# Splitting the attention phase's V, residual and x_mid transfers into column pieces with a semaphore each, and rescheduling them and the LoRA-down loads on the sync queue

A Trainium2 kernel in raw Bass, reviewed for correctness before it was run.

## The reference

~~~python
import numpy as np
import jax
import jax.numpy as jnp
def _softmax(x, axis=-1):
    return jax.nn.softmax(x, axis=axis)
def _gelu(x):
    return jax.nn.gelu(x, approximate=True)
def _silu(x):
    return jax.nn.silu(x)
def _sigmoid(x):
    return jax.nn.sigmoid(x)
def _layernorm(x, axis=-1, eps=1e-05):
    m = jnp.mean(x, axis=axis, keepdims=True)
    v = jnp.var(x, axis=axis, keepdims=True)
    return (x - m) / jnp.sqrt(v + eps)
def _scatter_add(tgt, idx, src, axis=0):
    return tgt.at[idx].add(src)
def _segment_sum(src, seg, n):
    return jax.ops.segment_sum(src, seg, n)
kernel_name = 'mk_flamingo_gated_d1_seqx_r4_c9df8a'
def setup_inputs(seed: int=0):
    np.random.seed(seed)
    _w = jnp.asarray
    def _rec_inputs():
        import jax
        import jax.numpy as jnp
        _rk = jax.random.key(seed)
        x = 7.22e-05 + 1 * jax.random.normal(jax.random.fold_in(_rk, 1), (16, 128, 1024), jnp.float32)
        _lenS = 128 - jax.random.randint(jax.random.fold_in(_rk, 7), (16,), 0, max(1, 128 // 4) + 1, jnp.int32)
        _lenS2 = 128 - jax.random.randint(jax.random.fold_in(_rk, 8), (16,), 0, max(1, 128 // 4) + 1, jnp.int32)
        _ctx_4096P = jax.random.normal(jax.random.fold_in(_rk, 11), (16, 16, 1024), jnp.float32)
        _ctx_4096c = jax.random.dirichlet(jax.random.fold_in(_rk, 511), 0.3 * jnp.ones((16,), jnp.float32), (16, 128))
        _ctx_4096t = jnp.einsum('bsk,bkd->bsd', _ctx_4096c, _ctx_4096P)
        _ctx_4096t = _ctx_4096t * jax.lax.rsqrt(jnp.mean(jnp.square(_ctx_4096t)) + 1e-12) * 0.953939
        ctx_4096 = 4.13588e-05 + 0.999923 * (_ctx_4096t + 0.3 * jax.random.normal(jax.random.fold_in(_rk, 611), (16, 128, 1024), jnp.float32))
        _g = jax.random.normal(jax.random.fold_in(_rk, 9001), (2, 1), jnp.float32)
        _g = jnp.sign(_g) * jnp.maximum(jnp.abs(_g), 1.0) + (_g == 0) * 1.0
        g_xattn = _g[0]
        g_ffn = _g[1]
        return (x, ctx_4096, g_xattn, g_ffn)
    x, ctx_4096, g_xattn, g_ffn = _rec_inputs()
    def _L0_xattn_setup():
        import jax, jax.numpy as jnp
        import numpy as np
        import math
        D_MODEL = 256
        NHEAD = 16
        MAX_SUP = 4
        DK = D_MODEL // NHEAD
        DM = D_MODEL * MAX_SUP
        B, S = (2, 256)
        key = jax.random.key(seed)
        ks = jax.random.split(key, 12)
        std = 0.02
        inp = {'q': jax.random.normal(ks[0], (B, S, DM), jnp.float32), 'k': jax.random.normal(ks[1], (B, S, DM), jnp.float32), 'v': jax.random.normal(ks[2], (B, S, DM), jnp.float32), 'Wq': jax.random.normal(ks[3], (DM, DM), jnp.float32) * std, 'bq': jnp.zeros((DM,), jnp.float32), 'Wk': jax.random.normal(ks[4], (DM, DM), jnp.float32) * std, 'bk': jnp.zeros((DM,), jnp.float32), 'Wv': jax.random.normal(ks[5], (DM, DM), jnp.float32) * std, 'bv': jnp.zeros((DM,), jnp.float32), 'interference': jax.random.normal(ks[6], (NHEAD, MAX_SUP, MAX_SUP), jnp.float32), 'amp': jnp.ones((1,), jnp.float32), 'Wo': jax.random.normal(ks[7], (DM, DM), jnp.float32) * std, 'bo': jnp.zeros((DM,), jnp.float32)}
        return inp
    _L0_xattn_all = _L0_xattn_setup()
    _L0_xattn_in = {k: v for k, v in _L0_xattn_all.items() if k in ('Wq', 'bq', 'Wk', 'bk', 'Wv', 'bv', 'interference', 'amp', 'Wo', 'bo')}
    del _L0_xattn_all
    def _L0_ffn_setup():
        import jax, jax.numpy as jnp
        import numpy as np
        import math
        B, S, IN, OUT = (4, 512, 1024, 1024)
        E, R, K = (8, 64, 128)
        SCALE = 64.0 / 64.0
        MULTIPLIER = 1.0
        key = jax.random.key(seed)
        ks = jax.random.split(key, 6)
        return {'x': jax.random.normal(ks[0], (B, S, IN), jnp.float32), 'W_org': jax.random.normal(ks[1], (OUT, IN), jnp.float32) * 0.02, 'lora_down': jax.random.normal(ks[2], (E, IN, R), jnp.float32) * 0.02, 'lora_up': jax.random.normal(ks[3], (E, R, OUT), jnp.float32) * 0.02, 'lora_keys': jax.random.normal(ks[4], (E, K), jnp.float32), 'Wq': jax.random.normal(ks[5], (K, IN), jnp.float32) * 0.02}
    _L0_ffn_all = _L0_ffn_setup()
    _L0_ffn_in = {k: v for k, v in _L0_ffn_all.items() if k in ('W_org', 'lora_down', 'lora_up', 'lora_keys', 'Wq')}
    del _L0_ffn_all
    return {'x': x, 'ctx_4096': ctx_4096, 'g_xattn': g_xattn, 'g_ffn': g_ffn, 'L0_xattn_Wq': _L0_xattn_in['Wq'], 'L0_xattn_bq': _L0_xattn_in['bq'], 'L0_xattn_Wk': _L0_xattn_in['Wk'], 'L0_xattn_bk': _L0_xattn_in['bk'], 'L0_xattn_Wv': _L0_xattn_in['Wv'], 'L0_xattn_bv': _L0_xattn_in['bv'], 'L0_xattn_interference': _L0_xattn_in['interference'], 'L0_xattn_amp': _L0_xattn_in['amp'], 'L0_xattn_Wo': _L0_xattn_in['Wo'], 'L0_xattn_bo': _L0_xattn_in['bo'], 'L0_ffn_W_org': _L0_ffn_in['W_org'], 'L0_ffn_lora_down': _L0_ffn_in['lora_down'], 'L0_ffn_lora_up': _L0_ffn_in['lora_up'], 'L0_ffn_lora_keys': _L0_ffn_in['lora_keys'], 'L0_ffn_Wq': _L0_ffn_in['Wq']}
def reference(x, ctx_4096, g_xattn, g_ffn, L0_xattn_Wq, L0_xattn_bq, L0_xattn_Wk, L0_xattn_bk, L0_xattn_Wv, L0_xattn_bv, L0_xattn_interference, L0_xattn_amp, L0_xattn_Wo, L0_xattn_bo, L0_ffn_W_org, L0_ffn_lora_down, L0_ffn_lora_up, L0_ffn_lora_keys, L0_ffn_Wq):
    import jax
    import jax.numpy as jnp
    def _L0_xattn_ref(q, k, v, Wq, bq, Wk, bk, Wv, bv, interference, amp, Wo, bo):
        import jax, jax.numpy as jnp
        import numpy as np
        import math
        D_MODEL = 256
        NHEAD = 16
        MAX_SUP = 4
        DK = D_MODEL // NHEAD
        DM = D_MODEL * MAX_SUP
        B, S = (2, 256)
        b, s, dm = q.shape
        H, M = (interference.shape[0], interference.shape[1])
        dk = dm // (H * M)
        def proj(x, W, bias):
            y = x @ W.T + bias
            y = y.reshape(b, s, H, dk, M)
            return jnp.transpose(y, (0, 2, 1, 3, 4))
        qh = proj(q, Wq, bq)
        kh = proj(k, Wk, bk)
        vh = proj(v, Wv, bv)
        def interfere(x):
            return x + 0.1 * amp[0] * jnp.einsum('bhsdi,hij->bhsdj', x, interference)
        qh, kh, vh = (interfere(qh), interfere(kh), interfere(vh))
        scores = jnp.einsum('bhqdm,bhkdm->bhqkm', qh, kh) / math.sqrt(dk)
        weights = jax.nn.softmax(scores, axis=3)
        out = jnp.einsum('bhqkm,bhkdm->bhqdm', weights, vh)
        out = jnp.transpose(out, (0, 2, 1, 3, 4)).reshape(b, s, dm)
        return out @ Wo.T + bo
    def _L0_ffn_ref(x, W_org, lora_down, lora_up, lora_keys, Wq):
        import jax, jax.numpy as jnp
        import numpy as np
        import math
        B, S, IN, OUT = (4, 512, 1024, 1024)
        E, R, K = (8, 64, 128)
        SCALE = 64.0 / 64.0
        MULTIPLIER = 1.0
        base = jnp.einsum('bsi,oi->bso', x, W_org)
        q = jnp.einsum('bi,ki->bk', x.mean(axis=1), Wq)
        scores = jnp.einsum('bk,ek->be', q, lora_keys) / math.sqrt(K)
        coeffs = jax.nn.softmax(scores, axis=-1)
        h = jnp.einsum('bsi,eir->bser', x, lora_down)
        delta = jnp.einsum('be,bser,ero->bso', coeffs, h, lora_up)
        return base + delta * (SCALE * MULTIPLIER)
    x = x + jnp.tanh(g_xattn[0]) * _L0_xattn_ref(_layernorm(x, axis=-1), ctx_4096, ctx_4096, L0_xattn_Wq, L0_xattn_bq, L0_xattn_Wk, L0_xattn_bk, L0_xattn_Wv, L0_xattn_bv, L0_xattn_interference, L0_xattn_amp, L0_xattn_Wo, L0_xattn_bo)
    x = x + jnp.tanh(g_ffn[0]) * _L0_ffn_ref(_layernorm(x, axis=-1), L0_ffn_W_org, L0_ffn_lora_down, L0_ffn_lora_up, L0_ffn_lora_keys, L0_ffn_Wq)
    return x
_drawn_inputs = setup_inputs
def setup_inputs(seed=0):
    import zlib
    import numpy as np
    out = dict(_drawn_inputs(seed))
    spreads = {'L0_xattn_bq': (0.0, 0.8),
     'L0_xattn_bk': (0.0, 0.8),
     'L0_xattn_bv': (0.0, 0.1),
     'L0_xattn_bo': (0.0, 0.1)}
    factors = {'L0_ffn_lora_keys': 8.0, 'L0_ffn_Wq': 8.0}
    for name, (base, spread) in spreads.items():
        noise = np.random.default_rng([zlib.crc32(name.encode()), seed]).standard_normal(out[name].shape)
        drawn = base * np.exp(spread * noise) if base else spread * noise
        out[name] = jnp.asarray(drawn.astype(out[name].dtype))
    for name, factor in factors.items():
        out[name] = (out[name] * factor).astype(out[name].dtype)
    return out
~~~

## The kernel before

This version passed the check below.

Parts that the change does not touch are left out, as marked.

~~~python
from contextlib import ExitStack
import concourse.bass as bass
from concourse import mybir
F32 = mybir.dt.float32
F32R = mybir.dt.float32r
ALU = mybir.AluOpType
ACT = mybir.ActivationFunctionType
AX = mybir.AxisListType
P = 128
EPS = 1e-5
class Job:
    def __init__(self, pe, dve, act=None, reads=0, pe_wait=None, act_wait=None, dve_wait=None,
                 act_pre=None, dve_pre=None):
        self.pe, self.dve, self.act, self.reads = pe, dve, act, reads
        self.pe_wait, self.act_wait, self.dve_wait = pe_wait, act_wait, dve_wait
        self.act_pre, self.dve_pre = act_pre, dve_pre
class Line:
    def __init__(self, banks, filled, scaled, emptied):
        self.banks, self.jobs = banks, []
        self.filled, self.scaled, self.emptied = filled, scaled, emptied
    def add(self, job):
        self.jobs.append(job)
# ... lines 23 to 25 left out
    def wait_filled(self, eng, end):
        eng.wait_ge(self.filled, sum(1 for job in self.jobs[:end] if job.pe))
    def run_tensor(self, pe):
        ring = len(self.banks)
        for n, job in enumerate(self.jobs):
            need = max(n + 1 - ring, job.reads, 0)
            if job.pe:
                if need:
                    pe.wait_ge(self.emptied, need)
                if job.pe_wait:
                    job.pe_wait(pe)
                job.pe(self.bank(n)).then_inc(self.filled, 1)
    def run_scalar(self, act):
        for n, job in enumerate(self.jobs):
# ... lines 40 to 60 left out
def build(nc, x, ctx_cols, g_xattn, g_ffn, wq, wk, wv, biases, interference, amp, wo_rows, bo,
          w_org_rows, down_rows, lora_up, keys_cols, w_key, out):
    NB, S, D = x.shape
    _, NH, NM = interference.shape
    DK = D // (NH * NM)
    HM = NH * NM
    NE, R, _ = lora_up.shape
    NK = w_key.shape[0]
    T = NB * S
    KC = D // P
    GB = 4
    NG = NB // GB
    GT = GB * S
    HALF = 512
    LC = NE * R // P
    STACK = 3 * DK
    KROWS, QROWS = STACK + 2, STACK + 4
    ROWS = 2 * STACK + 2
    OCT = P // DK
    NOCT = HM // OCT
    PAIRS = HM // 2
# ... lines 82 to 84 left out
    k_rows = nc.dram_tensor("k_rows", (NB, NOCT, 2, KROWS, 4 * P), F32, kind="Internal").ap()
    q_rows = nc.dram_tensor("q_rows", (NB, NOCT, 2, QROWS, 4 * P), F32, kind="Internal").ap()
    v_pad = nc.dram_tensor("v_pad", (T, PAIRS * 2 * 32), F32, kind="Internal").ap()
    x_mid = nc.dram_tensor("x_mid", (T, D), F32, kind="Internal").ap()
    top = ExitStack()
    with top:
        def sem(name):
            return top.enter_context(nc.semaphore(name))
        def sb(name, shape, dt=F32, stack=top):
            return stack.enter_context(nc.sbuf_tensor(name, shape, dt))
# ... lines 95 to 100 left out
        banks = [top.enter_context(nc.psum_tensor(f"bank{i}", [P, HALF], F32)) for i in range(8)]
# ... lines 102 to 132 left out
        KQ = 6
# ... lines 134 to 149 left out
        NRAW = 3
# ... lines 151 to 153 left out
        with ExitStack() as st, nc.Block() as block:
# ... lines 155 to 174 left out
            @block.gpsimd
            def _(pool):
                pool.memset(ident[:], 0.0).then_inc(s_id, 1)
                pool.wait_ge(s_id, 1)
                pool.affine_select(out=ident[:], in_=ident[:], compare_op=ALU.not_equal, fill=1.0, base=0,
                                   pattern=[[-1, P]], channel_multiplier=1).then_inc(s_id, 1)
# ... lines 181 to 305 left out
        def run_phase(block, line, plan, stores_end=None):
# ... lines 307 to 312 left out
            @block.tensor
            def _(pe):
                line.run_tensor(pe)
            @block.scalar
# ... lines 317 to 323 left out
        with proj, ExitStack() as st, nc.Block() as block:
# ... lines 325 to 357 left out
            def ctx_jobs(b):
                tile, landed = load_input(b)
                for half in range(2):
# ... lines 361 to 368 left out
                    t_end[b] = line.add(Job(
                        None, lambda bank, lo=lo, hi=hi, cols=cols: split_lo(lo, tile[:, cols], hi),
                        act=lambda bank, hi=hi, cols=cols: split_hi(hi, tile[:, cols]), act_wait=free, dve_wait=landed))
            def x_norm(b, job):
                n = NB + b
# ... lines 374 to 379 left out
            def projection_job(weight_end, input_end, second_half, hi_in, lo_in, bias, scratch, c, g, lo_section):
# ... lines 381 to 401 left out
                def store(sp):
                    sp.wait_ge(line.emptied, end)
                    for section in range(3):
                        src = lo if section == lo_section else hi
                        for a in range(2):
                            sp.dma_start(
# ... lines 408 to 413 left out
            def k_job(g, c):
                last = t_end[g * GB + GB - 1]
                return projection_job(wk_end[c], last - 1, last if c == 0 else 0, cT_hi, cT_lo,
                                      bias_mixed[:, 0, c:c + 1], k_rows, c, g, 2)
            def q_job(g, c):
                return projection_job(wq_end, t_end[NB + g * GB + GB - 1], 0, *x_place(g), bias_mixed[:, 1, c:c + 1],
                                      q_rows, c, g, 1)
            def v_job(b, half):
                n = 2 * b + half
                slot, use = n % 2, n // 2
                gslot = b % GB
                cols = slice(half * HALF, (half + 1) * HALF)
                def pe_fn(bank):
                    return three_products(
                        bank[:], lambda k: (cT_hi[:, gslot, k, :], cT_lo[:, gslot, k, :]),
                        lambda k: (wv_hi[:, k, cols], wv_lo[:, k, cols]), range(KC))
                def empty(bank):
                    def by_head(ap):
                        return ap.rearrange("t (c a d p) -> t c p a d", a=2, d=DK, p=4)
                    out = v_out[slot][:].rearrange("t (c p) a d -> t c p a d", p=4)
                    for a in range(2):
                        last = nc.vector.tensor_tensor(out[:, :, :, a, a * DK:(a + 1) * DK],
                                                       by_head(bank[:])[:, :, :, a, :],
                                                       by_head(bv_row[:, cols])[:, :, :, a, :], ALU.add)
                    return last
                def stage_free(dve):
# ... lines 440 to 443 left out
                def store(sp):
                    sp.wait_ge(line.emptied, end)
                    width = PAIRS * 32
                    sp.dma_start(v_pad[b * P:(b + 1) * P, half * width:(half + 1) * width],
                                 v_out[slot][:].rearrange("p q a d -> p (q a d)")).then_inc(s_vst[slot], 16)
                plan.append((end + 0.6, store))
                return job
            def bias_jobs():
# ... lines 452 to 462 left out
                for half in range(2):
# ... lines 464 to 468 left out
                    line.add(Job(row, lambda bank, half=half: nc.vector.tensor_copy(
                        bv_row[:, half * HALF:(half + 1) * HALF], bank[:]), reads=end))
            wk_end = {}
            def wk_chunk(c):
# ... lines 473 to 489 left out
            for g in range(NG):
                for b in range(g * GB, (g + 1) * GB):
                    v_job(b, 0)
                    if g + 1 < NG:
                        v_job(b, 1)
                        ctx_jobs(b + GB)
                        continue
                    xb = b - g * GB
                    for c in (2 * xb, 2 * xb + 1):
                        wq_end = mixed_chunk(line, ring, wq, c, w0_hi, w0_lo, reads=mix_scaled)
                    v_job(b, 1)
                    x_norm(xb, line.jobs[-4])
                    x_jobs(xb)
                if g + 1 < NG:
                    for c in range(KC):
                        job = k_job(g + 1, c)
                        if g + 2 == NG and c == 0:
                            def scale_mix(dve):
                                line.wait_filled(dve, wv_end)
# ... lines 509 to 512 left out
            for g in range(NG):
                for c in range(KC):
# ... lines 515 to 522 left out
                    if (g, c) == (NG - 1, 0):
                        def even_rows(dve):
                            for i, value in enumerate((0.0, 1.0)):
                                dve.wait_ge(s_vst[i], 16 * NB)
                                dve.memset(v_out[i][:], value).then_inc(s_even, 1)
                        job.dve_pre = even_rows
# ... lines 529 to 538 left out
                    if (g, c) == (NG - 1, 1):
                        def zero_first(dve):
                            line.wait_filled(dve, t_end[2 * NB - 1])
                            dve.memset(first_q[:].bitcast(F32), 0.0).then_inc(s_cleared, 1)
                        job.dve_pre = zero_first
# ... lines 544 to 552 left out
            def stores_end(sp):
                for i in range(2):
                    sp.wait_ge(s_stage[i], 96 * NG * KC)
                    sp.wait_ge(s_vst[i], 16 * NB)
            run_phase(block, line, plan, stores_end)
        wo_hi, wo_lo = place_a, place_c
        dn_hi, dn_lo = (half_place(place_b, i, NE * R) for i in range(2))
        v_place = [sb(f"v_place{i}", [P, 2 * D]) for i in range(2)]
        with ExitStack() as overlaid:
            dn_raw = [sb(f"dn_raw{i}", [P, NE * R], F32, overlaid) for i in range(2)]
            bo_row = sb("bo_row", [P, D], F32, overlaid)
        h_tiles = arriving("h_hi_first", 2)
        h_hi = sb("h_hi", [P, LC, GT], F32R)
        yin, raw_d = ([v_place[i][:, j * D:(j + 1) * D] for j in range(2)] for i in range(2))
        first_y = yin + h_tiles
        s_raw_d = [sem(f"s_raw_d{i}") for i in range(2)]
        with ExitStack() as st, nc.Block() as block:
            q_in = [first_q] + [sb(f"q_in{i}", [ROWS, 2, 4, P], F32R, st) for i in range(1, KQ)]
            k_in = [first_k, second_k] + [sb(f"k_in{i}", [ROWS, 4, P], F32R, st) for i in range(2, KQ)]
            v_in = [v[:].rearrange("p (q a d) -> p q a d", a=2, d=32) for v in v_place]
            NPT = 5
            probT = [sb(f"probT{i}", [P, 2, 2, 2, P], F32, st) for i in range(NPT)]
            NS = 3
            part = [sb(f"part{i}", [P, 2, 4, 4], F32, st) for i in range(NS)]
            turned = sb("turned", [P, 32], F32, st)
            pairs_min = sb("pairs_min", [P // 2, 32], F32, st)
            negmax = [sb(f"negmax{i}", [32, 32], F32, st) for i in range(NS)]
            neg_hi = [sb(f"neg_hi{i}", [32, 32], F32R, st) for i in range(NS)]
            neg_lo = [sb(f"neg_lo{i}", [32, 32], F32R, st) for i in range(NS)]
            raw_o, raw_s, other, sums_t = (sb(n, [P, HALF], F32, st) for n in ("raw_o", "raw_s", "other", "sums_t"))
            rec = sb("rec", [P, HALF // 32, 2], F32, st)
            o_norm = sb("o_norm", [P, HALF], F32, st)
            oT_hi = [sb(f"oT_hi{i}", [P, 4, P], F32R, st) for i in range(2)]
            oT_lo = [sb(f"oT_lo{i}", [P, 4, P], F32R, st) for i in range(2)]
            xb = [sb(f"xb{i}", [P, D], F32, st) for i in range(2)]
            gated = sb("gated", [P, HALF], F32, st)
            one_bank, two_bank, v_bank, o_bank = (banks[2 * i:2 * i + 2] for i in range(4))
            norm = LayerNorm("c", st)
            s_first = [sem(f"s_first{i}") for i in range(GB)]
            s_neg = [sem(f"s_neg{i}") for i in range(KQ)]
            s_v = [sem(f"s_v{i}") for i in range(2)]
            s_xb = [sem(f"s_xb{i}") for i in range(2)]
            s_x2st = [sem(f"s_x2st{i}") for i in range(2)]
            s_dn = [sem(f"s_dn{i}") for i in range(2)]
            s_zero = [sem(f"s_zero{i}") for i in range(2)]
            (s_one, s_part, s_max, s_nhi, s_nlo, s_two, s_exp, s_pv, s_ev, s_o, s_sum, s_turn, s_inv, s_n, s_ohi, s_olo,
             s_proj, s_y, s_x2, s_bo, s_bog, s_xbo, s_dhi, s_dlo, s_merge) = (
                sem(n) for n in ("s_one", "s_part", "s_max", "s_nhi", "s_nlo", "s_two", "s_exp", "s_pv", "s_ev", "s_o",
                                 "s_sum", "s_turn", "s_inv", "s_n", "s_ohi", "s_olo", "s_proj", "s_y", "s_x2", "s_bo",
                                 "s_bog", "s_xbo", "s_dhi", "s_dlo", "s_merge"))
            OCTS, HALVES = NB * NOCT, 2 * NB
            LAG = 3
            FIRST_V, O_LAG = 4 + LAG, 9
            SLOTS = FIRST_V + 4 * (HALVES - 1) + O_LAG + 8
            def half_at(s, lag):
                h, rest = divmod(s - FIRST_V - lag, 4)
                return h if rest == 0 and 0 <= h < HALVES else None
            def proj_at(s):
                h, j = divmod(s - FIRST_V - O_LAG, 4)
                if not 0 <= h < HALVES or j == 3:
                    return []
                return [(h, i // 4, i % 4) for i in ((0, 1, 2, 3, 4, 5, 6, 7)[8 * j // 3:8 * (j + 1) // 3])]
            NORMS = [((2, 0, 1, 3)[j], OCTS + LAG + 1 + 4 * j) for j in range(GB)]
            def dn_at(s):
                h = half_at(s, 2)
                return h // 2 - 1 if h is not None and h % 2 == 0 and 0 <= h // 2 - 1 < KC else None
            @block.sync
            def _(sp):
                def load_oct(o):
                    if 0 < o < KQ:
                        sp.wait_ge(s_zero[o % 2], (o + 1) // 2)
                    if o >= KQ:
                        sp.wait_ge(s_two, 2 * (o - KQ) + 2)
                    if o:
                        load_kq(sp, o, k_in[o % KQ], q_in[o % KQ], s_kq[o % KQ])
                def load_v(b):
                    if b >= 2:
                        sp.wait_ge(s_pv, 2 * (b - 1))
                    sp.dma_start(v_place[b % 2][:], v_pad[b * P:(b + 1) * P, :]).then_inc(s_v[b % 2], 16)
                def place_max(o):
                    row = q_in[o % KQ]
                    for i, (tile, ready) in enumerate(((neg_hi, s_nhi), (neg_lo, s_nlo))):
                        sp.wait_ge(ready, o + 1)
                        sp.dma_start(row[STACK + i:STACK + i + 1].rearrange("r a p (b t) -> r (a p b) t", t=32).bitcast(F32),
                                     tile[o % NS][:].bitcast(F32)).then_inc(s_neg[o % KQ], 16)
                def load_xb(b):
                    if b >= 2:
                        sp.wait_ge(s_x2st[b % 2], 16 * (b // 2))
                    sp.dma_start(xb[b % 2][:], x_t[b * P:(b + 1) * P, :]).then_inc(s_xb[b % 2], 16)
                def store_x2(b):
                    sp.wait_ge(s_x2, 2 * b + 2)
                    sp.dma_start(x_mid[b * P:(b + 1) * P, :], xb[b % 2][:]).then_inc(s_x2st[b % 2], 16)
                def load_dn(n):
                    if n >= 2:
                        sp.wait_ge(s_dlo, n - 1)
                    sp.dma_start(dn_raw[n % 2][:], down_rows[n * P:(n + 1) * P, :]).then_inc(s_dn[n % 2], 16)
                def load_first(i):
                    if i == 0:
                        sp.wait_ge(s_pv, HALVES - 2)
                    if i == 2:
                        sp.wait_ge(s_dlo, KC)
                        for j in range(2):
                            sp.wait_ge(s_x2st[j], 2 * 16)
                    sp.dma_start(first_y[i], x_mid[i * P:(i + 1) * P, :]).then_inc(s_first[i], 16)
                for o in range(1, LAG):
                    load_oct(o)
                for s in range(SLOTS):
                    if 1 <= s <= OCTS:
                        place_max(s - 1)
                    if s + LAG < OCTS:
                        load_oct(s + LAG)
                    if s == 0:
                        sp.dma_start(bo_row[:], bo.partition_broadcast(P)).then_inc(s_bo, 16)
                        load_v(0)
                    if s == 2:
                        load_v(1)
                    h = half_at(s, 1)
                    if h is not None:
                        if h % 2 and h // 2 + 2 < NB:
                            load_v(h // 2 + 2)
                        if h % 2:
                            load_xb(h // 2)
                    h = half_at(s, O_LAG + 6)
                    if h is not None and h % 2:
                        store_x2(h // 2)
                    if s == FIRST_V + 4 * (HALVES - 3) + 1:
                        for i in (2, 0, 1):
                            load_first(i)
                    if s == FIRST_V + 4 * (HALVES - 1) + 7:
                        sp.wait_ge(s_xbo, 2 * NB)
                        load_first(3)
                        sp.wait_ge(s_pv, HALVES)
                        sp.dma_start(raw_d[0][0:NK, 0:NE], keys_cols).then_inc(s_raw_d[0], 16)
                        sp.dma_start(raw_d[1], w_key).then_inc(s_raw_d[1], 16)
                    n = dn_at(s + 6)
                    if n is not None:
                        load_dn(n)
                for i in range(2):
                    sp.wait_ge(s_x2st[i], 16 * (NB // 2))
            @block.tensor
            def _(pe):
                def project(h, out, c):
                    b, k, slot = h // 2, 4 * (h % 2) + c, h % 2
                    cols = slice(out * HALF, (out + 1) * HALF)
                    if out == 0 and c == 0:
                        pe.wait_ge(s_olo, h + 1)
                    if c == 0 and h % 2 == 0 and b:
                        pe.wait_ge(s_y, 2 * (b - 1) + out + 1)
                    hi, lo = oT_hi[slot], oT_lo[slot]
                    pe.matmul(o_bank[out][:], hi[:, c, :], wo_hi[:, k, cols], start=(k == 0), stop=False)
                    pe.matmul(o_bank[out][:], hi[:, c, :], wo_lo[:, k, cols], start=False, stop=False)
                    last = pe.matmul(o_bank[out][:], lo[:, c, :], wo_hi[:, k, cols], start=False, stop=(k == KC - 1))
                    if c == 3:
                        last.then_inc(s_proj, 1)
                for s in range(SLOTS):
                    work = proj_at(s)
                    if s < OCTS:
                        slot = s % KQ
                        pe.wait_ge(s_kq[slot], 48 * (s // KQ + 1))
                        for p in range(4):
                            if s and p % 2 == 0:
                                pe.wait_ge(s_part, 2 * s - 1 + p // 2)
                            dst = one_bank[p // 2][:].rearrange("k (a p q) -> k a p q", a=2, p=2)[:, :, p % 2, :]
                            last = pe.matmul(dst, k_in[slot][:, p, :], q_in[slot][:, :, p, :], start=True, stop=True,
                                             skip_group_check=True)
                            if p % 2:
                                last.then_inc(s_one, 1)
                    h = half_at(s, 0)
                    if h is not None:
                        b = h // 2
                        pe.wait_ge(s_exp, 8 * h + 8)
                        if h % 2 == 0:
                            pe.wait_ge(s_v[b % 2], 16 * (b // 2 + 1))
                        if h:
                            pe.wait_ge(s_ev, 4 * h)
                        for i in range(4):
                            o = 4 * h + i
                            for a in range(2):
                                for p in range(4):
                                    last = pe.matmul(
                                        v_bank[a][32 * p:32 * p + 32, i * P:(i + 1) * P],
                                        v_in[b % 2][:, 4 * (o % NOCT) + p, a, :], probT[o % NPT][:, p // 2, a, p % 2, :],
                                        start=True, stop=True, skip_group_check=True)
                        last.then_inc(s_pv, 1)
                    for part_of in work[:(len(work) + 1) // 2]:
                        project(*part_of)
                    o = s - LAG
                    if 0 <= o < OCTS:
                        slot = o % KQ
                        pe.wait_ge(s_neg[slot], 32 * (o // KQ + 1))
                        for p in range(4):
                            if o and p % 2 == 0:
                                pe.wait_ge(s_exp, 2 * o - 1 + p // 2)
                            dst = two_bank[p // 2][:].rearrange("k (a p q) -> k a p q", a=2, p=2)[:, :, p % 2, :]
                            last = pe.matmul(dst, k_in[slot][:, p, :], q_in[slot][:, :, p, :], start=True, stop=True,
                                             skip_group_check=True)
                            if p % 2:
# ... lines 750 to 753 left out
            def _(act):
                def gate(b, out):
                    act.wait_ge(s_proj, 4 * b + 2 + out + 1)
                    if b or out:
                        act.wait_ge(s_x2, 2 * b + out)
                    act.activation(gated[:], o_bank[out][:], ACT.Copy, scale=gates[:, 0:1]).then_inc(s_y, 1)
                for s in range(SLOTS):
                    o = s - LAG
                    if 0 <= o < OCTS:
                        if o >= NPT:
                            act.wait_ge(s_pv, (o - NPT) // 4 + 1)
                        for i in range(2):
                            act.wait_ge(s_two, 2 * o + i + 1)
                            act.activation(probT[o % NPT][:, i].rearrange("k a p q -> k (a p q)"), two_bank[i][:],
                                           ACT.Exp).then_inc(s_exp, 1)
                    h = half_at(s, 0)
                    if h is not None:
                        act.wait_ge(s_pv, h + 1)
                        if h:
                            act.wait_ge(s_n, h)
                        act.activation(raw_o[:], v_bank[0][:], ACT.Copy, scale=side[:, 0:1]).then_inc(s_ev, 1)
                        act.activation(other[:], v_bank[1][:], ACT.Copy, scale=side[:, 1:2]).then_inc(s_ev, 1)
                    h = half_at(s, 1)
                    if h is not None:
                        if h:
                            act.wait_ge(s_inv, 2 * h)
                        act.activation(raw_s[:], v_bank[0][:], ACT.Copy, scale=side[:, 1:2]).then_inc(s_ev, 1)
                        act.activation(sums_t[:], v_bank[1][:], ACT.Copy, scale=side[:, 0:1]).then_inc(s_ev, 1)
                    h = half_at(s, 6)
                    if h is not None:
                        act.wait_ge(s_n, h + 1)
                        if h >= 2:
                            act.wait_ge(s_proj, 2 * (h - 1))
                        act.activation(oT_hi[h % 2][:].rearrange("p a b -> p (a b)"), o_norm[:], ACT.Copy).then_inc(s_ohi, 1)
                    for out, lag in ((0, O_LAG + 2), (1, O_LAG + 4)):
                        h = half_at(s, lag)
                        if h is not None and h % 2:
                            gate(h // 2, out)
                    n = dn_at(s)
                    if n is not None:
                        act.wait_ge(s_dn[n % 2], 16 * (n // 2 + 1))
                        act.activation(dn_hi[:, n, :], dn_raw[n % 2][:], ACT.Copy).then_inc(s_dhi, 1)
# ... lines 796 to 799 left out
            def _(dve):
                for i in range(1, KQ, 2):
                    dve.memset(q_in[i][:].bitcast(F32), 0.0).then_inc(s_zero[1], 1)
                for s in range(SLOTS):
# ... lines 804 to 817 left out
                    if s == 1:
                        dve.wait_ge(s_bo, 16)
                        dve.tensor_scalar(bo_row[:], bo_row[:], gates[:, 0:1], None, ALU.mult).then_inc(s_bog, 1)
                    h = half_at(s, 2)
                    if h is not None:
                        dve.wait_ge(s_sum, h + 1)
                        dve.transpose(sums_t[:], raw_s[:]).then_inc(s_turn, 1)
                    h = half_at(s, 3)
                    if h is not None:
                        dve.wait_ge(s_turn, h + 1)
                        by_head = sums_t[:].rearrange("p (c a d) -> p c a d", a=2, d=DK)
                        for a in range(2):
                            dve.reciprocal(rec[:, :, a:a + 1], by_head[:, :, 1 - a, 0:1]).then_inc(s_inv, 1)
                        dve.wait_ge(s_inv, 2 * h + 2)
                        dve.transpose(other[:], rec[:].unsqueeze(3).to_broadcast([P, HALF // 32, 2, DK])).then_inc(s_o, 1)
                    for n, (i, start) in enumerate(NORMS):
                        if start <= s < start + 4:
                            stages = norm.vector_stages(n, first_y[i], lambda dve: dve.wait_ge(s_first[i], 16))
                            stages[s - start](dve)
            @block.gpsimd
            def _(pool):
                for i in range(2, KQ, 2):
                    pool.memset(q_in[i][:].bitcast(F32), 0.0).then_inc(s_zero[0], 1)
                def add_gated(b, out):
                    cols = slice(out * HALF, (out + 1) * HALF)
                    pool.wait_ge(s_y, 2 * b + out + 1)
                    pool.wait_ge(s_xbo, 2 * b + out + 1)
                    pool.tensor_tensor(xb[b % 2][:, cols], xb[b % 2][:, cols], gated[:], ALU.add).then_inc(s_x2, 1)
                def add_bias(b, out):
                    cols = slice(out * HALF, (out + 1) * HALF)
                    if out == 0:
                        pool.wait_ge(s_bog, 1)
                        pool.wait_ge(s_xb[b % 2], 16 * (b // 2 + 1))
                    pool.tensor_tensor(xb[b % 2][:, cols], xb[b % 2][:, cols], bo_row[:, cols], ALU.add).then_inc(s_xbo, 1)
                for s in range(SLOTS):
                    if s < OCTS:
                        at = s % NS
                        pool.wait_ge(s_max, s + 1)
                        if s >= NS:
                            pool.wait_ge(s_neg[(s - NS) % KQ], 32 * ((s - NS) // KQ + 1))
                        pool.tensor_copy(neg_hi[at][:], negmax[at][:]).then_inc(s_nhi, 1)
                        pool.wait_ge(s_nhi, s + 1)
                        pool.tensor_tensor(neg_lo[at][:], negmax[at][:], neg_hi[at][:].bitcast(F32), ALU.subtract).then_inc(s_nlo, 1)
                    h = half_at(s, 4)
                    if h is not None:
                        pool.wait_ge(s_o, h + 1)
                        if h:
                            pool.wait_ge(s_olo, h)
                        pool.tensor_tensor(o_norm[:], raw_o[:], other[:], ALU.mult).then_inc(s_n, 1)
                    h = half_at(s, 1)
                    if h is not None:
                        pool.wait_ge(s_ev, 4 * h + 2)
                        pool.tensor_tensor(raw_o[:], raw_o[:], other[:], ALU.add).then_inc(s_merge, 1)
                        pool.wait_ge(s_ev, 4 * h + 4)
                        pool.tensor_tensor(raw_s[:], raw_s[:], sums_t[:], ALU.add).then_inc(s_sum, 1)
                    h = half_at(s, 7)
                    if h is not None:
                        pool.wait_ge(s_ohi, h + 1)
                        pool.tensor_tensor(oT_lo[h % 2][:].rearrange("p a b -> p (a b)"), o_norm[:],
                                           oT_hi[h % 2][:].rearrange("p a b -> p (a b)").bitcast(F32),
                                           ALU.subtract).then_inc(s_olo, 1)
                    for out, lag in ((0, O_LAG + 3), (1, O_LAG + 5)):
                        h = half_at(s, lag)
                        if h is not None and h % 2:
                            add_gated(h // 2, out)
                    for out, lag in ((0, 3), (1, 6)):
                        h = half_at(s, lag)
                        if h is not None and h % 2:
                            add_bias(h // 2, out)
                    n = dn_at(s - 1)
                    if n is not None:
                        pool.wait_ge(s_dhi, n + 1)
                        pool.tensor_tensor(dn_lo[:, n, :], dn_raw[n % 2][:], dn_hi[:, n, :].bitcast(F32),
                                           ALU.subtract).then_inc(s_dlo, 1)
        with ExitStack() as st, nc.Block() as block:
# ... lines 893 to 911 left out
            arrive = raw_d + spare + up_hi_tiles
            s_arrive = s_raw_d + [sem(f"s_arrive{i}") for i in range(2, len(arrive))]
            s_up = [sem(f"s_up{i}") for i in range(LC)]
            s_yin = [sem(f"s_yin{i}") for i in range(2)]
            s_xres = [sem(f"s_xres{i}") for i in range(2)]
            s_ost = [sem(f"s_ost{i}") for i in range(2)]
            s_small, s_smalle = sem("s_small"), sem("s_smalle")
            line, plan = new_line("d"), []
            ring = RawRing(line, plan, arrive, s_arrive, preloaded=2)
            t_end = {}
            ARRIVAL = [g * GB + i for g in range(NG) for i in ((0, 1, 2, 3) if g % 2 == 0 else (3, 0, 1, 2))]
            OUT_ORDER = [g * GB + i for g in range(NG) for i in ((1, 2, 3, 0) if g % 2 == 0 else (0, 1, 2, 3))]
            def slot_of(b):
                return b % GB + b // GB % 2
            def y_norm(n, job):
                b, slot, use = ARRIVAL[n], n % 2, (n - GB) // 2
                free = t_end[ARRIVAL[n - 2 if use else n - GB]]
                def load(sp):
                    line.wait_filled(sp, free)
                    sp.dma_start(yin[slot], x_mid[b * P:(b + 1) * P, :]).then_inc(s_yin[slot], 16)
                plan.append((free - 0.45, load))
                job.dve_pre = norm.vector_steps(n - GB, yin[slot], lambda dve: dve.wait_ge(s_yin[slot], 16 * (use + 1)))
                job.act_pre = norm.scalar_step(n - GB)
            def y_jobs(n):
                b = ARRIVAL[n]
                at = slot_of(b)
                tile, wait = (first_y[n], None) if n < GB else (yin[n % 2], norm.done(n - GB))
                t_end[b] = transpose_jobs(line, tile, wait, yT_hi[:, at, :, :], yT_lo[:, at, :, :],
                                          sums=msum[:, :, b % GB:b % GB + 1])
            def key_jobs():
                slot, landed = ring.take(keys_cols)
                slot2, landed2 = ring.take(w_key)
                def both(pe):
                    landed(pe)
                    landed2(pe)
                def pe_fn(bank):
                    for k in range(KC):
# ... lines 949 to 998 left out
            def h_job(g, c, coef_end):
# ... lines 1000 to 1003 left out
                def hi_fn(bank):
                    for i in range(GB):
                        tok = slice(i * P, (i + 1) * P)
                        last = nc.scalar.activation(h_hi[:, c, tok], bank[:, tok], ACT.Copy, scale=coefc[:, c, i:i + 1])
                    return last
                def lo_fn(bank):
                    for i in range(GB):
                        tok = slice(i * P, (i + 1) * P)
                        last = nc.vector.scalar_tensor_tensor(
                            out=h_lo[:, c, tok], in0=bank[:, tok], scalar=coefc[:, c, i:i + 1],
# ... lines 1014 to 1018 left out
            def out_job(n, half, h_end):
                b, slot = OUT_ORDER[n], n % 2
                i, at, cols = b % GB, slot_of(b), slice(half * HALF, (half + 1) * HALF)
                tok = slice(i * P, (i + 1) * P)
                def station(k):
                    if k == KC:
# ... lines 1025 to 1028 left out
                def moving(k):
                    if k < KC:
                        return wg_hi[:, k, cols], wg_lo[:, k, cols]
                    return up_hi[:, k - KC, cols], up_lo[:, k - KC, cols]
                part = raw_d[slot][:, cols]
                job = Job(
                    lambda bank: three_products(bank[:], station, moving, range(KC + LC)),
# ... lines 1036 to 1039 left out
                if half == 0:
                    def load(sp):
                        if n < 2:
                            sp.wait_ge(line.emptied, base_end)
                        else:
                            sp.wait_ge(s_ost[slot], 16 * (n // 2))
                        sp.dma_start(raw_d[slot], x_mid[b * P:(b + 1) * P, :]).then_inc(s_xres[slot], 16)
                    plan.append((base_end + 0.1 if n < 2 else out_end[n - 2] + 0.8, load))
                else:
# ... lines 1049 to 1087 left out
            def stores_end(sp):
                for i in range(2):
                    sp.wait_ge(s_ost[i], 16 * (NB // 2))
            run_phase(block, line, plan, stores_end)
def kernel(**inputs):
# ... lines 1093 to 1103 left out
    laid = {
# ... lines 1105 to 1112 left out
        "interference": np.tile(att("interference").transpose(1, 0, 2), (P // parts, 1, 1)),
# ... lines 1114 to 1124 left out
    for name, laid_out in laid.items():
        a = np.ascontiguousarray(laid_out)
        arrays[f"in_{name}"] = a
        args.append(nc.dram_tensor(f"in_{name}", a.shape, mybir.dt.from_np(a.dtype), kind="ExternalInput").ap())
    args.append(nc.dram_tensor("out_x", given["x"].shape, F32, kind="ExternalOutput").ap())
# ... lines 1130 to 1133 left out
~~~

## The change

The attention phase moves V, the residual rows and the updated rows in whole-row DMAs that sit in front of the latency-critical `place_max` and `load_oct` transfers. The change cuts V into four 512-column quarters and the x transfers into two halves, gives each piece its own semaphore, and spreads the issues over the slots. Pieces can then be refilled or stored as soon as their own half is consumed. The LoRA-down chunk work moves from even to odd halves so that it falls in quieter slots.

~~~diff
--- before.py
+++ after.py
@@ -589,11 +589,11 @@
             one_bank, two_bank, v_bank, o_bank = (banks[2 * i:2 * i + 2] for i in range(4))
             norm = LayerNorm("c", st)
             s_first = [sem(f"s_first{i}") for i in range(GB)]
             s_neg = [sem(f"s_neg{i}") for i in range(KQ)]
-            s_v = [sem(f"s_v{i}") for i in range(2)]
-            s_xb = [sem(f"s_xb{i}") for i in range(2)]
-            s_x2st = [sem(f"s_x2st{i}") for i in range(2)]
+            s_v = [[sem(f"s_v{i}_{j}") for j in range(4)] for i in range(2)]
+            s_xb = [[sem(f"s_xb{i}_{j}") for j in range(2)] for i in range(2)]
+            s_x2st = [[sem(f"s_x2st{i}_{j}") for j in range(2)] for i in range(2)]
             s_dn = [sem(f"s_dn{i}") for i in range(2)]
             s_zero = [sem(f"s_zero{i}") for i in range(2)]
             (s_one, s_part, s_max, s_nhi, s_nlo, s_two, s_exp, s_pv, s_ev, s_o, s_sum, s_turn, s_inv, s_n, s_ohi, s_olo,
              s_proj, s_y, s_x2, s_bo, s_bog, s_xbo, s_dhi, s_dlo, s_merge) = (
@@ -614,9 +614,9 @@
                 return [(h, i // 4, i % 4) for i in ((0, 1, 2, 3, 4, 5, 6, 7)[8 * j // 3:8 * (j + 1) // 3])]
             NORMS = [((2, 0, 1, 3)[j], OCTS + LAG + 1 + 4 * j) for j in range(GB)]
             def dn_at(s):
                 h = half_at(s, 2)
-                return h // 2 - 1 if h is not None and h % 2 == 0 and 0 <= h // 2 - 1 < KC else None
+                return h // 2 - 1 if h is not None and h % 2 and 0 <= h // 2 - 1 < KC else None
             @block.sync
             def _(sp):
                 def load_oct(o):
                     if 0 < o < KQ:
@@ -624,25 +624,28 @@
                     if o >= KQ:
                         sp.wait_ge(s_two, 2 * (o - KQ) + 2)
                     if o:
                         load_kq(sp, o, k_in[o % KQ], q_in[o % KQ], s_kq[o % KQ])
-                def load_v(b):
+                def load_v(b, quarter):
                     if b >= 2:
-                        sp.wait_ge(s_pv, 2 * (b - 1))
-                    sp.dma_start(v_place[b % 2][:], v_pad[b * P:(b + 1) * P, :]).then_inc(s_v[b % 2], 16)
+                        sp.wait_ge(s_pv, 2 * (b - 2) + 1 + quarter // 2)
+                    cols = slice(quarter * HALF, (quarter + 1) * HALF)
+                    sp.dma_start(v_place[b % 2][:, cols], v_pad[b * P:(b + 1) * P, cols]).then_inc(s_v[b % 2][quarter], 16)
                 def place_max(o):
                     row = q_in[o % KQ]
                     for i, (tile, ready) in enumerate(((neg_hi, s_nhi), (neg_lo, s_nlo))):
                         sp.wait_ge(ready, o + 1)
                         sp.dma_start(row[STACK + i:STACK + i + 1].rearrange("r a p (b t) -> r (a p b) t", t=32).bitcast(F32),
                                      tile[o % NS][:].bitcast(F32)).then_inc(s_neg[o % KQ], 16)
-                def load_xb(b):
+                def load_xb(b, out):
+                    cols = slice(out * HALF, (out + 1) * HALF)
                     if b >= 2:
-                        sp.wait_ge(s_x2st[b % 2], 16 * (b // 2))
-                    sp.dma_start(xb[b % 2][:], x_t[b * P:(b + 1) * P, :]).then_inc(s_xb[b % 2], 16)
-                def store_x2(b):
-                    sp.wait_ge(s_x2, 2 * b + 2)
-                    sp.dma_start(x_mid[b * P:(b + 1) * P, :], xb[b % 2][:]).then_inc(s_x2st[b % 2], 16)
+                        sp.wait_ge(s_x2st[b % 2][out], 16 * (b // 2))
+                    sp.dma_start(xb[b % 2][:, cols], x_t[b * P:(b + 1) * P, cols]).then_inc(s_xb[b % 2][out], 16)
+                def store_x2(b, out):
+                    cols = slice(out * HALF, (out + 1) * HALF)
+                    sp.wait_ge(s_x2, 2 * b + out + 1)
+                    sp.dma_start(x_mid[b * P:(b + 1) * P, cols], xb[b % 2][:, cols]).then_inc(s_x2st[b % 2][out], 16)
                 def load_dn(n):
                     if n >= 2:
                         sp.wait_ge(s_dlo, n - 1)
                     sp.dma_start(dn_raw[n % 2][:], down_rows[n * P:(n + 1) * P, :]).then_inc(s_dn[n % 2], 16)
@@ -650,10 +653,10 @@
                     if i == 0:
                         sp.wait_ge(s_pv, HALVES - 2)
                     if i == 2:
                         sp.wait_ge(s_dlo, KC)
-                        for j in range(2):
-                            sp.wait_ge(s_x2st[j], 2 * 16)
+                        for j in range(4):
+                            sp.wait_ge(s_x2st[j % 2][j // 2], 2 * 16)
                     sp.dma_start(first_y[i], x_mid[i * P:(i + 1) * P, :]).then_inc(s_first[i], 16)
                 for o in range(1, LAG):
                     load_oct(o)
                 for s in range(SLOTS):
@@ -662,20 +665,25 @@
                     if s + LAG < OCTS:
                         load_oct(s + LAG)
                     if s == 0:
                         sp.dma_start(bo_row[:], bo.partition_broadcast(P)).then_inc(s_bo, 16)
-                        load_v(0)
-                    if s == 2:
-                        load_v(1)
-                    h = half_at(s, 1)
-                    if h is not None:
-                        if h % 2 and h // 2 + 2 < NB:
-                            load_v(h // 2 + 2)
-                        if h % 2:
-                            load_xb(h // 2)
-                    h = half_at(s, O_LAG + 6)
-                    if h is not None and h % 2:
-                        store_x2(h // 2)
+                    if 1 <= s < 9:
+                        load_v((s - 1) // 4, (s - 1) % 4)
+                    for quarter in range(4):
+                        h = half_at(s, 1 + quarter if quarter < 2 else quarter - 1)
+                        if h is not None and h % 2 == quarter // 2 and h // 2 + 2 < NB:
+                            load_v(h // 2 + 2, quarter)
+                    for out, lag in ((0, -1), (1, 1)):
+                        h = half_at(s, lag)
+                        if h is not None and h % 2:
+                            load_xb(h // 2, out)
+                    for out, lag in ((0, O_LAG + 4), (1, O_LAG + 6)):
+                        h = half_at(s, lag)
+                        if h is not None and h % 2:
+                            store_x2(h // 2, out)
+                    n = dn_at(s + 6)
+                    if n is not None:
+                        load_dn(n)
                     if s == FIRST_V + 4 * (HALVES - 3) + 1:
                         for i in (2, 0, 1):
                             load_first(i)
                     if s == FIRST_V + 4 * (HALVES - 1) + 7:
@@ -686,10 +694,10 @@
                         sp.dma_start(raw_d[1], w_key).then_inc(s_raw_d[1], 16)
                     n = dn_at(s + 6)
                     if n is not None:
                         load_dn(n)
-                for i in range(2):
-                    sp.wait_ge(s_x2st[i], 16 * (NB // 2))
+                for i in range(4):
+                    sp.wait_ge(s_x2st[i % 2][i // 2], 16 * (NB // 2))
             @block.tensor
             def _(pe):
                 def project(h, out, c):
                     b, k, slot = h // 2, 4 * (h % 2) + c, h % 2
@@ -720,10 +728,10 @@
                     h = half_at(s, 0)
                     if h is not None:
                         b = h // 2
                         pe.wait_ge(s_exp, 8 * h + 8)
-                        if h % 2 == 0:
-                            pe.wait_ge(s_v[b % 2], 16 * (b // 2 + 1))
+                        for quarter in (2 * (h % 2), 2 * (h % 2) + 1):
+                            pe.wait_ge(s_v[b % 2][quarter], 16 * (b // 2 + 1))
                         if h:
                             pe.wait_ge(s_ev, 4 * h)
                         for i in range(4):
                             o = 4 * h + i
@@ -846,9 +854,9 @@
                 def add_bias(b, out):
                     cols = slice(out * HALF, (out + 1) * HALF)
                     if out == 0:
                         pool.wait_ge(s_bog, 1)
-                        pool.wait_ge(s_xb[b % 2], 16 * (b // 2 + 1))
+                    pool.wait_ge(s_xb[b % 2][out], 16 * (b // 2 + 1))
                     pool.tensor_tensor(xb[b % 2][:, cols], xb[b % 2][:, cols], bo_row[:, cols], ALU.add).then_inc(s_xbo, 1)
                 for s in range(SLOTS):
                     if s < OCTS:
                         at = s % NS
~~~

## The check

The check is the build for the chip, then a run in the instruction-level simulator with its race detector on. The run must end, and the outputs must be finite and agree with the reference within bounds. The ways it can end:

A. it passes
B. a data race: two accesses to the same memory (SBUF, PSUM or DRAM) that nothing orders, a PSUM bank conflict among them
C. a semaphore race: a wait that different increments can meet, or an increment or clear that is not ordered with a wait and can change what the wait sees
D. deadlock or hang: instructions wait on each other for ever, whether the build finds the cycle, the simulator stops, or the run times out
E. NaN or inf turns up in an output or on the way
F. wrong values: finite, but they differ from the reference by more than the check allows
G. a read of memory that was never written or still holds another tile's data, or an access out of bounds
H. the build refuses the kernel: no space, an operand or instruction that the hardware rules do not allow, or a check of the builder such as low-precision accumulation
I. the chip stops the program with an error

## The review, before the run

The sizes are NB=16, NOCT=8, OCTS=128, HALVES=32, FIRST_V=7, O_LAG=9, KC=8 and SLOTS=148.

**V quarters: safe.**
- A quarter is 512 of 2048 columns, which is 8 pairs. Half h reads pairs 16*(h%2) to 16*(h%2)+15, so it reads quarters 2*(h%2) and 2*(h%2)+1. PE waits on exactly those two.
- The refill waits for `s_pv >= 2*(b-2)+1+quarter//2`, which is the completion of the half that last read those columns.
- First loads go out in slots 1–8. PE first needs batch 0 at slot 7 and batch 1 at slot 15.
- Refills go out one or two slots after the PV matmuls they wait for, so no cycle forms.

**xb halves: safe.**
- `load_xb(b,0)` is in slot 8b+10 and `load_xb(b,1)` in slot 8b+12. The stores of b-2 that they wait for are in slots 8b+8 and 8b+10, so they are issued earlier.
- The wait `16*(b//2)` equals the number of earlier stores of that parity and half.
- `add_bias` now waits on its own half, in slots 8b+14 and 8b+17, after both loads.
- The negative lag in `half_at(s, -1)` gives h<0 early on, which the range test rejects.

**x_mid stores: safe.**
- `s_x2 >= 2*b+out+1` matches the order of `add_gated`, in slots 8b+23 and 8b+25. The stores are in slots 8b+24 and 8b+26.
- `load_first(2)` waits for 32 on all four semaphores, which covers batches 0–3. The final waits of `16*(NB//2)` match 8 stores each.

**Semaphore supply.** The change adds ten. The visible lists stay under the 256 on the core, of which some are reserved, though some declarations are not shown.

**dn schedule.** The new parity gives n at slot 21+8n on ACT, one slot later on GpSimd, and the load at slot 15+8n. The last consumer is at slot 78, before the `s_dlo >= KC` wait at slot 124. The move itself is sound.

**dn loads: the place that deserves least trust.** The sync loop now contains this sequence twice:

`n = dn_at(s + 6)` / `if n is not None:` / `load_dn(n)`

One copy is added after the `store_x2` loop. The old copy remains at the end of the slot body. Both run in every slot 15+8n, so each chunk is loaded twice into the same `dn_raw[n % 2]`. Each copy does `.then_inc(s_dn[n % 2], 16)`.

At slot 15, n=0 takes no wait in `load_dn`. Two DMAs to `dn_raw[0]` go out back to back with nothing between them. The Trainium skill's DMA page says that two DMAs through one engine or queue are not ordered, and that only a completion semaphore orders them. This is already an unordered write against write.

The consumer's count was not changed: `act.wait_ge(s_dn[n % 2], 16 * (n // 2 + 1))`. For n=0 it waits for 16 of the 32 in flight. By that count alone, the second DMA may still be writing while ACT reads `dn_raw[0]` into `dn_hi` and GpSimd reads it into `dn_lo`. The 16 may also be made of increments from both DMAs.

For n=2, ACT waits for 32, which the duplicate of n=0 has already supplied. That wait therefore does not order ACT after the n=2 load. The guard `s_dlo >= n-1` covers the readers of the earlier chunk.

No wait reaches the total of 32 per chunk.

Both copies carry the same bytes, and the loads run six slots ahead of their use. The values would probably come out right, so wrong numbers or a hang are unlikely. The race detector is what should object.

Two verdicts are close. The overlapping writes to `dn_raw[0]` occur at slot 15, while the wait on `s_dn[0]` executes at ACT's slot 21. A data race is the more likely first report.

Chances: A 4, B 66, C 24, D 2, E 0, F 2, G 1, H 1, I 0.

Forecast: B

## The result

The version failed with a data race.

~~~text
RaceCondition: Single-core race (core 0)
WRITE(dn_raw0) without proper synchronization with prior op WRITE(dn_raw0) that updates s_dn0 to 16, but this WRITE only waited on s_dn0 >= 0. Both are SDMA packets (numbered per (queue, engine) ring, over the whole run, in the order their producers registered them): prior is packets on HWDGE queue of SP (qSPDynamicHW) engines 0,1,2,3,4,5,6,7,8,9,10,11,12,13,14,15 (#590 on engine 0); current is packets on HWDGE queue of SP (qSPDynamicHW) engines 0,1,2,3,4,5,6,7,8,9,10,11,12,13,14,15 (#591 on engine 0): same ring (engine 0), but no packet from #590 up to (not including) #591 carries DMB or WB,  [cut]
Prior Instruction I-5193 :  SP DMACopy out=[dt.float32@dn_raw0_set:[[512, 128], [1, 512]]] in=[dt.float32@in_down_rows_set:[[512, 128], [1, 512]]] queue=qSPDynamicHW mode=Copy oob_is_err=True cce_op=AluOpType.bypass single_packet=False ant_dge_precooked=True  update:S[s_dn0]+=16
Current Instruction I-5194 :  SP DMACopy out=[dt.float32@dn_raw0_set:[[512, 128], [1, 512]]] in=[dt.float32@in_down_rows_set:[[512, 128], [1, 512]]] queue=qSPDynamicHW mode=Copy oob_is_err=True cce_op=AluOpType.bypass single_packet=False ant_dge_precooked=True  update:S[s_dn0]+=16
~~~

## The repair

A later version passed the same check. Against the failing version:

~~~diff
--- before.py
+++ after.py
@@ -674,21 +674,18 @@
                             load_v(h // 2 + 2, quarter)
                     for out, lag in ((0, -1), (1, 1)):
                         h = half_at(s, lag)
                         if h is not None and h % 2:
                             load_xb(h // 2, out)
                     for out, lag in ((0, O_LAG + 4), (1, O_LAG + 6)):
                         h = half_at(s, lag)
                         if h is not None and h % 2:
                             store_x2(h // 2, out)
-                    n = dn_at(s + 6)
-                    if n is not None:
-                        load_dn(n)
                     if s == FIRST_V + 4 * (HALVES - 3) + 1:
                         for i in (2, 0, 1):
                             load_first(i)
                     if s == FIRST_V + 4 * (HALVES - 1) + 7:
                         sp.wait_ge(s_xbo, 2 * NB)
                         load_first(3)
                         sp.wait_ge(s_pv, HALVES)
                         sp.dma_start(raw_d[0][0:NK, 0:NE], keys_cols).then_inc(s_raw_d[0], 16)
                         sp.dma_start(raw_d[1], w_key).then_inc(s_raw_d[1], 16)
~~~

## Why

**The fault.** The change adds this block to the sync engine's slot loop, after the `store_x2` loop:

`n = dn_at(s + 6)` / `if n is not None:` / `load_dn(n)`

The same three lines already stood at the end of the slot body, and the change keeps them there. Both copies run in every slot where `dn_at(s + 6)` gives a chunk, so each chunk is loaded twice into one tile.

**How the message comes about.** `dn_at(s + 6)` calls `half_at(s + 6, 2)`, which needs s + 6 - 7 - 2 = 4h. With the new parity test h is odd, and h = 2n + 3, so s = 15 + 8n. Chunk 0 falls in slot 15 and chunk 7 in slot 71.

Two conditionals lie between the copies, for slots 124 and 138. Neither holds in a `load_dn` slot, so the two calls are back to back on SP. This fits the neighbouring instructions I-5193 and I-5194 in the report.

For n = 0, `load_dn` skips `sp.wait_ge(s_dlo, n - 1)`. Both DMAs write all of `dn_raw[0]` from the same rows, and each adds 16 to `s_dn[0]`. Only the very first increment takes `s_dn0` to 16, so the prior write in the report is the first copy for n = 0. The current write is the second copy, and it had waited on `s_dn0 >= 0`, that is, on nothing. Both are on the same SP queue, which the tool does not accept as an order.

**What else the second copy breaks.** The report shows one race, so the following is from the code only.
- ACT's wait, `act.wait_ge(s_dn[n % 2], 16 * (n // 2 + 1))`, still assumes 16 per chunk. For n = 2 it asks for 32, and chunk 0 alone already supplies 32.
- That wait then does not order ACT after the load of chunk 2.
- Each semaphore ends at 4 × 32 = 128 while ACT never asks for more than 64, so some loads have no wait on that semaphore that covers them.

**The repair.** It deletes the added three lines and nothing else. Each chunk is then loaded once, and `s_dn[n % 2]` rises by 16 per chunk as ACT's wait assumes. The next load into the same tile waits on `s_dlo >= n - 1`, which follows ACT's wait for the earlier load and both readers of it. This is a cure: the extra writes are gone, and with them the extra counts.

Raising ACT's wait to 32 per chunk would leave the two writes unordered (not run). Deleting the old copy instead should do as well, since no code acts between the two places in those slots (not run).

**What had nothing to do with it.** The repaired version keeps the V quarters, the xb and `x_mid` halves, their semaphores and the odd parity in `dn_at`, and it passes. Those parts of the change are cleared by that run.

**Not settled.** The tail of the message is cut. Whether later findings would have been reported as data races or as semaphore races, and whether the failing version's outputs were right, no run shows.

## On a chip

The reported pair itself writes identical bytes, so that overlap alone would most likely leave right data. The doubled increments leave ACT's wait for chunk 2 too low: chunk 0's increments alone meet it. This rests on the code and on the Trainium skill's DMA page, which says DMAs on one queue are not ordered in their writes and that two in flight on one semaphore can satisfy a wait early; no chip run is shown.

## The review in hindsight

The forecast was right, in cause and in letter. The deciding step was to read the whole sync loop after the change rather than only the added lines. That showed "The sync loop now contains this sequence twice", where the diff shows one copy as an addition and the other as unchanged context.

The review then took n = 0 in slot 15, saw that `load_dn` takes no wait there, and named the two writes to `dn_raw[0]`. That is exactly the pair in the report.

It separated B from C by order of execution: the writes meet at slot 15, while the wait on `s_dn[0]` is reached on ACT at slot 21. The result agrees with that order. Its clearance of the V, xb and `x_mid` pieces is confirmed by the repaired version, which keeps them all and passes.

## What to carry to other kernels

When a change moves an issue point within a loop, check that the old one is gone; an unchanged context line can be the second copy of an added one. For each DMA semaphore, count the increments per trip against the consumer's wait: here 32 per chunk stood against a wait that grew by 16. Two DMAs on the SP queue that write the same bytes of a tile need a completion wait between them even when they carry the same data.
